# A change to a kernel

A Trainium2 kernel in raw Bass. Each change is traced through the code before it is run; then its result is given, and at the end why.

## The inputs

From the reference program:

~~~python
kernel_name = 'mk_adj_resnorm_d4_adj_256_762a5c'
~~~

The reference program's inputs, by name, type and shape:

~~~text
x: float32 [2708, 256]
adj: float32 [2708, 2708]
L0_gnn_gat_W: float32 [3, 256, 256]
L0_gnn_gat_a: float32 [3, 512, 1]
L0_gnn_edge_Wih: float32 [768, 256]
L0_gnn_edge_Whh: float32 [768, 256]
L0_gnn_edge_bih: float32 [768]
L0_gnn_edge_bhh: float32 [768]
L0_gnn_node_Wih: float32 [768, 256]
L0_gnn_node_Whh: float32 [768, 256]
L0_gnn_node_bih: float32 [768]
L0_gnn_node_bhh: float32 [768]
L1_gnn_W: float32 [256, 256]
L1_gnn_b: float32 [256]
L2_gnn_W: float32 [2, 256, 128]
L2_gnn_a: float32 [2, 256, 1]
L3_gnn_W: float32 [256, 256]
L3_gnn_a_src: float32 [4, 64]
L3_gnn_a_dst: float32 [4, 64]
L3_gnn_bias: float32 [256]
~~~

## The kernel

This version passes the check below. Parts that the changes do not touch are left out, as marked.

~~~python
from contextlib import ExitStack, contextmanager
import numpy as np
import concourse.bass as bass
from concourse import mybir
F32 = mybir.dt.float32
BF16 = mybir.dt.bfloat16
ALU = mybir.AluOpType
ACT = mybir.ActivationFunctionType
AX_X = mybir.AxisListType.X
RMAX = bass.bass_isa.ReduceOp.max
P = 128
N = 2708
D = 256
KD = D // P
T = -(-N // P)
TAIL = N - (T - 1) * P
RPC = 4
W = RPC * P
CH = -(-T // RPC)
WL = N - (CH - 1) * W
QUADS = T // 4
H0, H2, H3 = 3, 2, 4
C2, C3 = D // H2, D // H3
NEG = -1e30
EPS = 1e-5
SLOPE = 0.2
class Unit:
    def __init__(self, c, last, n, tile, slot, k, diag, end):
        self.c, self.last, self.n, self.tile, self.slot, self.k, self.diag, self.end = c, last, n, tile, slot, k, diag, end
        self.q = slot % 2
        self.kp = TAIL if (isinstance(tile, int) and tile == T - 1) else P
        self.w = WL if last else W
        self.rows = [P] * RPC if not last else [P, TAIL]
        uses = 6 if slot < 2 else 5
        per = 32 if last else 16
        self.loaded = 16 * uses * c + per * (k + 1)
        self.loaded1 = 16 * (uses * c + k + 1)
        self.first = last or (isinstance(k, int) and k == 0)
    def slot_free(self):
        return self.n + 3 if (self.first and self.slot < 2) else self.n + 1
def sweep_chunks(eng, body):
    with eng.Fori(0, CH - 1) as c:
        body(c, False)
    body(CH - 1, True)
def sweep_units(eng, c, last, step):
# ... lines 46 to 74 left out
def tile_pairs(eng, step, links=None, chain=None):
    with eng.Fori(0, T // 2 - 1) as g:
        with (chain.loop(g, T // 2 - 1, 2 * links) if chain else ExitStack()):
            for q in range(2):
                step(g * 2 + q, q, P)
    for q in range(2):
        ins = step(T - 2 + q, q, P if q == 0 else TAIL)
    return ins
class Chain:
    def __init__(self, eng, sem):
        self.eng, self.sem, self.base, self.local = eng, sem, 0, 0
    def __call__(self, ins):
        ins.then_inc(self.sem, 1)
        self.local += 1
        self.eng.wait_ge(self.sem, self.base + self.local)
    @contextmanager
    def loop(self, turn, turns, links):
        before = self.base + self.local
# ... lines 93 to 96 left out
FULL = ((P, slice(0, T - 1)), (TAIL, slice(T - 1, T)))
def build(nc, x, adj, gat_W, gat_a, e_Wih, e_Whh, e_bih, e_bhh, n_Wih, n_Whh, n_bih, n_bhh,
          W1, b1, W2, a2, W3, a_src, a_dst, b3, out):
    V, S, G, PE = nc.vector, nc.scalar, nc.gpsimd, nc.tensor
    e_rows = nc.dram_tensor("e_rows", (H0, T * P), F32).ap()
    m_rows = nc.dram_tensor("m_rows", (H0, T * P), F32).ap()
    r2_rows = nc.dram_tensor("r2_rows", (H2, T * P), F32).ap()
# ... lines 104 to 110 stand in the diff
        def sb(*shape, dt=F32):
            n = int(np.prod(shape))
            words = n if dt == F32 else (n + 1) // 2
            a = arena[:, top[0]:top[0] + words]
            top[0] += words + words % 2
            assert top[0] <= ARENA, top[0]
            if dt != F32:
                a = a.bitcast(dt)
            if len(shape) > 1:
                names = "abcd"[:len(shape)]
                a = a.rearrange(f"p ({' '.join(names)}) -> p {' '.join(names)}", **dict(zip(names, shape)))
            return a
        def sem(name):
            return ctx.enter_context(nc.semaphore(name))
        ident = sb(P)
        noteye = sb(P)
        ones = sb(P)
        zrow = sb(W, dt=BF16)
        xnat = sb(T, D)
        dn = sb(T)
# ... lines 131 to 138 stand in the diff
        wcat3 = sb(KD, D + 2 * H3)
        w1T = sb(KD, D)
        b1_bc = sb(D)
# ... lines 142 to 144 left out
        rows_s = sb(P)
        smalls = sb(8, T * H3)
        sum_bc = sb(D)
# ... lines 148 to 154 stand in the diff
        a3_bc = sb(2, H3, C3)
        prod = sb(D * H0)
        w1n = sb(KD, D)
        top[0] = stage_base
# ... lines 159 to 171 left out
        top[0] = l0_base
# ... lines 173 to 176 left out
        top[0] = l0_base
# ... lines 178 to 182 left out
        top[0] = stage_base
# ... lines 184 to 187 left out
        top[0] = stage_base + T * (H0 * D + 2 * H0)
        sb(T, D)
        top[0] = l0_base
# ... lines 191 to 199 left out
        g_n = sb(D)
        g_d = sb(D)
        g_e = sb(D)
# ... lines 203 to 218 stand in the diff
        tmp = sb(T, D)
        tmp2 = sb(T, D)
        assert top[0] <= end_of_3
        def bank(i, n=1):
            return psum[:, i:i + n, :].rearrange("p b n -> p (b n)")
        psT = [bank(6), bank(7)]
        waits_seen = sem("waits_seen")
        loaded, x_again = sem("loaded"), sem("x_again")
# ... lines 227 to 239 stand in the diff
        mbc_in, c_arg = sem("mbc_in"), sem("c_arg")
        g_in, g_wps, g_wok = sem("g_in"), sem("g_wps"), sem("g_wok")
        g_staged, g_tps, g_tok, g_ready, g_pre, g_thok, g_tok2, g_nok = (
            sem(f"g_{s}") for s in ("staged", "tps", "tok", "ready", "pre", "thok", "tok2", "nok"))
        ln_var = [sem(f"ln_var{i}") for i in range(4)]
        ln_std = [sem(f"ln_std{i}") for i in range(4)]
        deg_in, deg_out = sem("deg_in"), sem("deg_out")
        h1_st, h1_ps, h1_ok, h1_mm, h1_done = (sem(f"h1_{s}") for s in ("st", "ps", "ok", "mm", "done"))
        cm_in = [sem(f"cm_in{i}") for i in range(2)]
# ... lines 249 to 258 stand in the diff
            barriers[name] = barriers.get(name, 0) + 1
            eng.drain().then_inc(stage_done, 1)
            eng.wait_ge(stage_done, 5 * barriers[name])
        def settle(eng):
            eng.sem_inc(waits_seen, 1)
        def load(eng, dst, src, s):
            eng.dma_start(dst, src).then_inc(s, 16)
# ... lines 266 to 268 left out
        def tl(a, t, nr):
            if isinstance(t, int):
                return a[0:nr, t, :]
            return a[0:nr, bass.ds(t, 1), :].rearrange("p a d -> p (a d)")
# ... lines 273 to 279 stand in the diff
                    "p (r d) -> p r d", r=RPC))
            V.tensor_copy(dst[:, c * RPC, :], acc[:, 0:width])
            return V.tensor_copy(dst[0:TAIL, c * RPC + 1, :], acc[0:TAIL, width:2 * width])
        def sp_blocks(sp, k):
            s = sw[k]
            def chunk(c, last):
                def step(u):
                    sp.wait_ge(s["transposed"], u.slot_free())
                    col = bass.ds(u.tile * P, u.kp)
                    if not last:
                        load(sp, blk_of(k)[:, u.slot, :, 0:u.kp],
                             adj[bass.ds(c * W, W), col].rearrange("(r p) n -> p r n", p=P), s["blk_in"][u.slot])
                    else:
                        for r, nr in enumerate(u.rows):
                            load(sp, blk_of(k)[0:nr, u.slot, r, 0:u.kp], adj[c * W + r * P:c * W + r * P + nr, col],
                                 s["blk_in"][u.slot])
# ... lines 296 to 299 left out
        def sp_rows(sp, k, dram, heads, bc):
            sp.wait_ge(rows[k][2], 1)
            load(sp, dram.rearrange("h (t p) -> (h t) p", p=P), rows_s[0:heads * T, :], rows[k][3])
            sp.wait_ge(rows[k][3], 16)
# ... lines 304 to 309 left out
        def _(sp):
# ... lines 311 to 326 left out
            diag = bass.AP(adj.tensor, 0, [[N + 1, P], [P * (N + 1), T - 1], [1, 1]])
            sp.dma_start(dn[:, 0:T - 1].unsqueeze(2), diag, allow_slow_non_contiguous=True).then_inc(loaded, 16)
            diag_tail = bass.AP(adj.tensor, (T - 1) * P * (N + 1), [[N + 1, TAIL], [1, 1]])
            sp.dma_start(dn[0:TAIL, T - 1:T], diag_tail, allow_slow_non_contiguous=True).then_inc(loaded, 16)
# ... lines 331 to 335 left out
            def row_tile(t, q, nr):
                sp.wait_ge(b_rowfree, t + 1)
                load(sp, arow[0:nr, q, :], adj[bass.ds(t * P, nr), :], b_in[q])
# ... lines 339 to 343 left out
            def chunk(c, last):
# ... lines 345 to 349 left out
                def step(u):
                    sp.wait_ge(s["transposed"], u.slot_free())
                    col = bass.ds(u.tile * P, u.kp)
                    if not last:
                        load(sp, blk[:, u.slot, :, 0:u.kp],
                             adj[bass.ds(c * W, W), col].rearrange("(r p) n -> p r n", p=P), s["blk_in"][u.slot])
                    else:
                        for r, nr in enumerate(u.rows):
                            load(sp, blk[0:nr, u.slot, r, 0:u.kp], adj[c * W + r * P:c * W + r * P + nr, col],
                                 s["blk_in"][u.slot])
# ... lines 360 to 386 left out
            def chunk3(c, last):
                w = WL if last else W
                def step(u):
                    sp.wait_ge(s["mask_ok"], u.slot_free())
                    load(sp, blk2[0:u.kp, u.slot].rearrange("p r n -> p (r n)")[:, 0:w],
                         adj[bass.ds(u.tile * P, u.kp), bass.ds(c * W, w)], s["blk_in"][u.slot])
# ... lines 393 to 397 left out
            sp.dma_start(out[(T - 1) * P:N, :], xnat[0:TAIL, T - 1, :]).then_inc(stored, 16)
            sp.wait_ge(stored, 32)
        def pool_diag(pool, k, what):
            s = sw[k]
            def chunk(c, last):
                nd = 4 if not last else 2
                def step(u):
                    if u.diag is None:
                        return
                    pool.wait_ge(s["blk_in"][u.slot], u.loaded)
                    r, nr = u.diag, u.rows[u.diag]
                    b = blk_of(k)[0:nr, u.slot, r, 0:nr]
                    mat = (noteye if what == ALU.mult else ident)[0:nr, 0:nr]
                    G.tensor_tensor(b, b, mat, what).then_inc(s["diag_ok"], 1)
# ... lines 412 to 419 left out
        def _(pool):
# ... lines 421 to 435 left out
            def row_tile(t, q, nr):
                pool.wait_ge(b_in[q], 8 * (t - q) + 16)
                b = arow[0:nr, q, bass.ds(t * P, nr)]
                G.tensor_tensor(b, b, noteye[0:nr, 0:nr], ALU.mult).then_inc(b_diag, 1)
# ... lines 440 to 443 left out
            def gate_tile(t, q, nr):
# ... lines 445 to 447 left out
                G.tensor_copy(st[0:nr, q, 2], tl(xnat, t, nr)).then_inc(g_staged, 1)
# ... lines 449 to 453 left out
            def maxima(i, heads):
                pool.wait_ge(cm_in[i], 1)
                G.partition_all_reduce(cmax[:, 0:heads], cpart[:, 0:heads], P, RMAX).then_inc(cm_ok[i], 1)
# ... lines 457 to 463 stand in the diff
            maxima(1, H3)
            s = sw["L3"]
            pool.sem_inc(s["mask_ok"], 4)
            def chunk3(c, last):
                w = WL if last else W
                def step(u):
                    pool.wait_ge(s["blk_in"][u.slot], u.loaded1)
                    pool.wait_ge(s["p_ok"], u.n * H3 + H3)
                    settle(pool)
                    G.tensor_scalar(msk[0:u.kp, u.q, 0:w], blk2[0:u.kp, u.slot].rearrange("p r n -> p (r n)")[:, 0:w],
                                    0.5, None, ALU.is_gt).then_inc(s["mask_ok"], 1)
# ... lines 475 to 478 left out
        def pe_project(pe, i, wcat, cols):
            staged, xt_ps, xt_ok, proj_ps, proj_ok = projs[i]
            pe.sem_inc(xt_ps, 2)
            def tile(t, q, nr):
# ... lines 483 to 488 left out
                for kk in range(KD):
                    for b, (lo, hi) in enumerate(splits(cols)):
                        last = PE.matmul(bank(2 * q + b)[0:nr, 0:hi - lo], xT[:, q, kk, 0:nr], wcat[:, kk, lo:hi],
# ... lines 492 to 497 stand in the diff
        def splits(cols):
            return [(0, cols)] if cols <= 512 else [(0, 512), (512, cols)]
        def pe_rows(k, src, heads):
            PE.transpose(bank(5)[0:heads * T, 0:P], src, ident[:, :]).then_inc(rows[k][1], 1)
        def transposes(pe, k, u, c, last):
            s = sw[k]
            if u.diag is None or k == "L1":
                pe.wait_ge(s["blk_in"][u.slot], u.loaded)
            else:
                pe.wait_ge(s["diag_ok"], (c * 4 + u.diag + 1))
# ... lines 508 to 511 left out
        def pe_sweep(pe, k, nbanks, psT_free, products, tr=True):
            s = sw[k]
            if tr:
                pe.sem_inc(s["transposed"], 4)
            pe.sem_inc(s["mm_done"], 2)
            def chunk(c, last):
                pe.wait_ge(s["acc_free"], c + 1)
# ... lines 519 to 524 left out
                def step(u):
                    products(u)
                sweep_ahead(pe, c, last, front, step)
            sweep_chunks(pe, chunk)
        def accumulate(u, mms):
            for i, (o, b, l, r) in enumerate(mms):
                ins = PE.matmul(o, l, r, start=False, stop=False, skip_group_check=True)
            return ins
        def unit_done(u, ins, s, nbanks):
            if u.end:
                for b in range(nbanks):
                    ins = PE.matmul(bank(b), zrow[0:1, 0:P], zrow[0:1, :], start=False, stop=True)
            ins.then_inc(s["mm_done"], 1)
        @block.tensor
        def _(pe):
            pe.wait_ge(const_ok, 1)
            pe.wait_ge(loaded, 16 * (2 + 4 * KD + 8))
# ... lines 542 to 545 left out
            ins.then_inc(w1T_ok, 1)
# ... lines 547 to 550 left out
            def free_A(u):
                pe.wait_ge(s["at_ok"], u.n + 1)
            def products_A(u):
                rhs_x = xnat[0:u.kp, u.tile, :] if isinstance(u.tile, int) else \
                    xnat[0:u.kp, bass.ds(u.tile, 1), :].rearrange("p a d -> p (a d)")
                pe.wait_ge(s["at_ok"], u.n + 3)
# ... lines 557 to 559 left out
                mms = []
# ... lines 561 to 572 left out
            def free_C(u):
                pe.wait_ge(s["p_ok"], u.n * H0 + H0)
            def products_C(u):
                for h in range(H0):
                    pe.wait_ge(s["p_ok"], 2 * H0 + u.n * H0 + h + 1)
                    rhs_h = hW[0:u.kp, bass.ds(u.tile, 1), h * D:(h + 1) * D].rearrange("p a d -> p (a d)")
                    mms = [(bank(0, 6)[0:nr, (r * H0 + h) * D:(r * H0 + h + 1) * D], (r * H0 + h) // 2,
# ... lines 580 to 598 left out
            pe.sem_inc(g_tps, 2)
            def gate_tile(t, q, nr):
# ... lines 601 to 609 left out
                for g in range(2):
# ... lines 611 to 613 left out
                    for kk in range(KD):
# ... lines 615 to 618 left out
                        ins = PE.matmul(nh[:, D:2 * D], Hh, wh[:, kk, 2 * D:3 * D], start=False, stop=kk == 1,
                                        skip_group_check=True)
# ... lines 621 to 623 left out
            stage_end(pe, "pe")
            s = sw["L1"]
            def free_1(u):
# ... lines 627 to 634 stand in the diff
            pe_sweep(pe, "L1", 2, free_1, products_1)
            stage_end(pe, "pe")
            pe.sem_inc(h1_ps, 2)
# ... lines 638 to 652 left out
            pe.wait_ge(fg_ok[0], 1)
            pe_rows("r2", smalls[:, 6, 0:H2 * T], H2)
            s2 = sw["L2"]
# ... lines 656 to 673 stand in the diff
            stage_end(pe, "pe")
            pe.wait_ge(fg_ok[1], 1)
# ... lines 676 to 698 stand in the diff
            def tile(t, q, nr):
                act.wait_ge(xt_ps, t + 1)
                settle(act)
                S.copy(xs[0:nr, q, :], tl(xnat, t, nr)).then_inc(staged, 1)
# ... lines 703 to 705 left out
            act.sem_inc(proj_ps, 2)
            tile_pairs(act, tile)
        def act_rows(act, k, heads):
            act.wait_ge(rows[k][1], 1)
            S.copy(rows_s[0:heads * T, :], bank(5)[0:heads * T, 0:P]).then_inc(rows[k][2], 1)
# ... lines 711 to 713 left out
        def act_copy_sweep(act, k, dst):
            s = sw[k]
            act.sem_inc(s["at_ok"], 2)
            def chunk(c, last):
                def step(u):
                    act.wait_ge(s["transposed"], u.n + 5)
                    act.wait_ge(s["mm_done"], u.n + 1)
# ... lines 721 to 736 stand in the diff
        @block.scalar
        def _(act):
            act.wait_ge(w1T_ok, 1)
            S.copy(w1T.rearrange("p k f -> p (k f)"), bank(4)[:, 0:KD * D])
            stage_end(act, "act")
            act_project(act, 0)
            stage_end(act, "act")
# ... lines 744 to 754 stand in the diff
                    settle(act)
                    S.activation(srow[0:nr, sl, :], srow[0:nr, sl, :], ACT.Exp, bias=col(negm, h, t, nr),
                                 accum_out=col(den, h, t, nr)).then_inc(b_exp, 1)
            tile_pairs(act, row_tile)
# ... lines 759 to 761 left out
            def chunk(c, last):
                def step(u):
                    act.wait_ge(c_arg, u.n + 2)
                    S.activation(E[0:u.kp, u.q, :, 0:u.w], E[0:u.kp, u.q, :, 0:u.w], ACT.Exp).then_inc(s["y_ok"], 1)
# ... lines 766 to 769 left out
            for i in range(4):
                for kk in range(KD):
                    for g0 in (0, 3):
                        act.wait_ge(g_wps, n + 1)
                        S.copy(g_wT[:, i, kk, g0 * P:(g0 + 3) * P], bank(n % 4)[:, 0:3 * P]).then_inc(g_wok, 1)
                        n += 1
            act.sem_inc(g_tok, 1)
            def gate_tile(t, q, nr):
                act.wait_ge(g_tps, t + 3)
                act.wait_ge(g_ready, 2 * t + 1)
                S.copy(sT[:, q].rearrange("p j k n -> p (j k) n")[:, :, 0:nr],
                       bank(4, 2)[:, 0:3 * D].rearrange("p (i n) -> p i n", n=P)[:, :, 0:nr]).then_inc(g_tok, 1)
                for g in range(2):
                    act.wait_ge(g_pre, 2 * t + g + 3)
                    S.activation(g_th[0:nr], g_rz[0:nr], ACT.Tanh, scale=0.5).then_inc(g_thok, 1)
                    act.wait_ge(g_tok2, 2 * t + g + 1)
                    S.activation(g_n[0:nr], g_t[0:nr], ACT.Tanh).then_inc(g_nok, 1)
            act.sem_inc(g_ready, 3)
# ... lines 788 to 795 left out
            def tile1(t, q, nr):
                act.wait_ge(h1_ps, t + 1)
                settle(act)
                S.copy(xs[0:nr, q, :], tl(raw1, t, nr)).then_inc(h1_st, 1)
# ... lines 800 to 802 left out
            act.sem_inc(h1_mm, 2)
# ... lines 804 to 808 left out
            def factors(i, heads):
                act.wait_ge(fg_in[i], 1)
# ... lines 811 to 817 stand in the diff
                ins = S.activation(tmp[0:nr, ts], tmp[0:nr, ts], ACT.Exp)
            ins.then_inc(elu_ok, 1)
            act_std(act, 2)
            stage_end(act, "act")
            act_project(act, 2)
# ... lines 823 to 829 stand in the diff
        def dve_project(dve, i, dst, cols):
            staged, xt_ps, xt_ok, proj_ps, proj_ok = projs[i]
            dve.sem_inc(proj_ok, 2)
            def tile(t, q, nr):
                dve.wait_ge(proj_ps, t + 3)
                for b, (lo, hi) in enumerate(splits(cols)):
                    ins = V.tensor_copy(dst[0:nr, bass.ds(t, 1), lo:hi].rearrange("p a d -> p (a d)"),
                                        bank(2 * q + b)[0:nr, 0:hi - lo])
                ins.then_inc(proj_ok, 1)
            tile_pairs(dve, tile)
# ... lines 840 to 850 stand in the diff
            link(V.reciprocal(rstd, rstd))
            def scale(t, q, nr):
                return V.tensor_scalar(tl(xnat, t, nr), tl(xnat, t, nr), mv[0:nr, bass.ds(t, 1), 0], rstd[0:nr, bass.ds(t, 1)],
                                ALU.subtract, ALU.mult)
            link(tile_pairs(dve, scale))
        def head_vector(link, wv, av, dst):
            _, hh, ff = wv.shape
# ... lines 858 to 860 left out
        def node_sum(dve, link, i):
            link(V.tensor_reduce(part, proj[:, 0:T - 1, 0:D].rearrange("p t d -> p d t"), AX_X, ALU.add))
            V.tensor_tensor(part[0:TAIL], part[0:TAIL], proj[0:TAIL, T - 1, 0:D], ALU.add).then_inc(sx_in[i], 1)
            dve.wait_ge(sx_ok[i], 1)
            V.tensor_copy(sum_bc, bank(4)[:, 0:D])
# ... lines 866 to 872 stand in the diff
            dve.wait_ge(loaded, 16 * (2 + 4 * KD + 8))
            for kk in range(KD):
                w0 = wcat0[:, kk, 0:H0 * D].rearrange("p (h f) -> p h f", h=H0)
                w2 = wcat2[:, kk, 0:D].rearrange("p (h f) -> p h f", h=H2)
# ... lines 877 to 896 left out
            dve.sem_inc(s["acc_free"], 1)
            def chunkA(c, last):
                def step(u):
                    dve.wait_ge(s["at_ok"], u.n + 3)
                    dve.wait_ge(s["mm_done"], u.n + 1)
                    V.tensor_scalar(Mp[0:u.kp, u.q, 0:u.w], AT[0:u.kp, u.q, 0:u.w], 0.0, None, ALU.is_gt)
                    V.tensor_scalar(Mm[0:u.kp, u.q, 0:u.w], AT[0:u.kp, u.q, 0:u.w], 0.0, None, ALU.is_lt
                                    ).then_inc(s["mask_ok"], 1)
                sweep_units(dve, c, last, step)
                dve.wait_ge(s["mm_done"], (c + 1) * T + 2)
                empty(c, last, bank(0, 2), D, ns)
                empty(c, last, bank(2), 18, E18.rearrange("p t s h -> p t (s h)")).then_inc(s["acc_free"], 1)
            sweep_chunks(dve, chunkA)
            dve.wait_ge(s["acc_free"], CH + 1)
# ... lines 911 to 917 left out
            dve.wait_ge(rows["e"][4], 16 * H0)
            dve.sem_inc(b_rowfree, 2)
            dve.sem_inc(b_exp, 2)
            def row_tile(t, q, nr):
                dve.wait_ge(b_diag, t + 1)
                dve.wait_ge(b_sum, t + 1)
                link(V.tensor_scalar(mbias[0:nr, :], arow[0:nr, q, :], 0.0, NEG, ALU.is_le, ALU.mult))
                dve.sem_inc(b_rowfree, 1)
                for h in range(H0):
                    sl = (q * H0 + h) % 2
                    dve.wait_ge(b_exp, H0 * t + h + 1)
                    settle(dve)
                    link(V.tensor_tensor_reduce(out=srow[0:nr, sl, :], in0=mbias[0:nr, :], in1=e_bc[0:nr, h, :], scale=1.0,
                                                scalar=3 * NEG, op0=ALU.add, op1=ALU.max, accum_out=mrow[0:nr, sl:sl + 1]))
                    V.tensor_scalar(col(negm, h, t, nr), mrow[0:nr, sl:sl + 1], -1.0, None, ALU.mult).then_inc(b_negm, 1)
# ... lines 933 to 939 left out
            dve.sem_inc(s["acc_free"], 1)
            dve.sem_inc(s["p_ok"], 2 * H0)
            dve.sem_inc(c_arg, 1)
            def chunkC(c, last):
# ... lines 944 to 950 left out
                def step(u):
                    dve.wait_ge(s["transposed"], u.n + 5)
                    dve.wait_ge(s["mm_done"], u.n + 1)
                    dve.wait_ge(s["y_ok"], u.n + 1)
                    for h in range(H0):
                        V.tensor_tensor(PA[0:u.kp, u.q, h, 0:u.w], E[0:u.kp, u.q, h, 0:u.w],
                                        psT[u.q][0:u.kp, 0:u.w], ALU.mult).then_inc(s["p_ok"], 1)
                sweep_ahead(dve, c, last, exponents, step)
                dve.wait_ge(s["mm_done"], (c + 1) * T + 2)
                sizes = [P] * RPC if not last else [P, TAIL]
# ... lines 961 to 971 left out
                ins.then_inc(s["acc_free"], 1)
# ... lines 973 to 977 left out
            dve.sem_inc(g_pre, 2)
# ... lines 979 to 984 left out
            def gate_tile(t, q, nr):
                X = tl(xnat, t, nr)
                for g in range(2):
                    dve.wait_ge(g_ready, 2 * t + g + 4)
                    V.tensor_tensor(g_rz[0:nr], bank(2 * g)[0:nr], g_brz[0:nr, g], ALU.add)
                    V.tensor_tensor(g_nh[0:nr], bank(2 * g + 1)[0:nr], g_bnh[0:nr, g], ALU.add).then_inc(g_pre, 1)
# ... lines 991 to 1009 left out
            link(V.tensor_scalar(zero, rowsum, 0.0, None, ALU.is_equal))
            dve.sem_inc(deg_in, 1)
            dve.wait_ge(deg_out, 1)
            link(V.tensor_tensor(rowsum, rowsum, zero, ALU.add))
# ... lines 1014 to 1020 stand in the diff
            stage_end(dve, "dve")
            s1 = sw["L1"]
            dve.sem_inc(s1["acc_free"], 1)
            def chunk1(c, last):
                dve.wait_ge(s1["mm_done"], (c + 1) * T + 2)
                empty(c, last, bank(0, 2), D, raw1).then_inc(s1["acc_free"], 1)
            sweep_chunks(dve, chunk1)
            stage_end(dve, "dve")
            dve.sem_inc(h1_done, 2)
# ... lines 1030 to 1033 left out
            def tile1(t, q, nr):
# ... lines 1035 to 1037 left out
                dve.sem_inc(h1_done, 1)
# ... lines 1039 to 1041 left out
            for i, (heads, cf) in enumerate(((H2, C2), (H3, C3))):
# ... lines 1043 to 1048 left out
                sm = lambda j: smalls[:, j, 0:heads * T].rearrange("p (h t) -> p h t", h=heads)
# ... lines 1050 to 1054 left out
                link(V.tensor_reduce(cpart[:, 0:heads], sm(0)[:, :, 0:T - 1], AX_X, ALU.max))
                V.tensor_tensor(cpart[0:TAIL, 0:heads], cpart[0:TAIL, 0:heads], sm(0)[0:TAIL, :, T - 1], ALU.max
                                ).then_inc(cm_in[i], 1)
# ... lines 1058 to 1081 stand in the diff
                            dve.wait_ge(s["transposed"], u.n + 5)
                            V.tensor_scalar(msk[0:u.kp, u.q, 0:u.w], psT[u.q][0:u.kp, 0:u.w], 0.0, None, ALU.is_gt
                                            ).then_inc(s["mask_ok"], 1)
                            dve.wait_ge(s["mask_ok"], u.n + 3)
# ... lines 1086 to 1129 stand in the diff
                    for nr, ts in FULL:
                        a, b = tmp[0:nr, ts], tmp2[0:nr, ts]
                        link(V.tensor_scalar(b, a, 0.0, -1.0, ALU.max, ALU.add))
                        link(V.tensor_tensor(xnat[0:nr, ts], xnat[0:nr, ts], b, ALU.add))
# ... lines 1134 to 1147 left out
_OUT = (N, D)
# ... lines 1149 to 1151 left out
def kernel(**inputs):
# ... lines 1153 to 1156 left out
    for name in _NAMES:
        a = np.ascontiguousarray(inputs[name])
        arrays[f"in_{name}"] = a
        args.append(nc.dram_tensor(f"in_{name}", a.shape, mybir.dt.from_np(a.dtype), kind="ExternalInput").ap())
    args.append(nc.dram_tensor("out_x", _OUT, F32, kind="ExternalOutput").ap())
# ... lines 1162 to 1164 left out
~~~

## The check

Each version is built for the chip and then run in the instruction-level simulator with its race detector on. The run must end, and the outputs must be finite and agree with the reference within bounds. A version can fail by a data race, a semaphore race, a deadlock, NaN or inf, wrong values, a read of memory that it has not written, or a refusal by the build. The simulator fills memory that was never written with NaN and refuses most reads of bytes that still belong to an earlier tile.

## Change 1, to the kernel above

~~~diff
--- before.py
+++ after.py
@@ -104,7 +104,7 @@
     r3_rows = nc.dram_tensor("r3_rows", (H3, T * P), F32).ap()
     heads2 = nc.dram_tensor("heads2", (H2 * N, C2), F32).ap()
     with ExitStack() as ctx:
-        ARENA = 51 * 1024
+        ARENA = 53000
         arena = ctx.enter_context(nc.sbuf_tensor("arena", [P, ARENA], F32))
         psum = ctx.enter_context(nc.psum_tensor("banks", [P, 8, 512], F32))
         top = [0]
@@ -131,8 +131,7 @@
         rowsum = sb(T)
         mv = sb(T, 2)
         rstd = sb(T)
-        bnst = sb(2, 6)
-        bnag = sb(2, 2)
+        bnst = sb(T, 6)
         mrow = sb(2)
         wcat0 = sb(KD, H0 * D + 2 * H0)
         wcat2 = sb(KD, D + 2 * H2)
@@ -148,7 +147,6 @@
         part = sb(D)
         cpart = sb(H3)
         cmax = sb(H3)
-        minus_one = sb(1)
         stage_base = top[0]
         a0_bc = sb(H0, 2, D)
         a2_bc = sb(H2, 2, C2)
@@ -203,16 +201,24 @@
         g_out = sb(2, D)
         assert top[0] <= l0_base + 4 * RPC * P + H0 * W + 4 * H0 * W, top[0]
         top[0] = stage_base
-        rhs = sb(T * H3 * (C3 + 1))
-        raw = sb(T * H3 * (C3 + 1))
+        xd = sb(T, D)
+        raw1 = sb(T, D)
         proj = sb(T, D + 2 * H3)
         blk2 = sb(4, RPC, P)
         msk = sb(2, W, dt=BF16)
+        stage_w = sb(2, H3 * (C3 + 1))
+        S2 = sb(H2, W)
+        den2 = sb(T, H2)
         free_from = top[0]
         r_bc = sb(H3, N)
         Y = sb(2, H3, W)
         PM = sb(2, H3, W)
         end_of_3 = top[0]
+        top[0] = stage_base
+        rawT2 = sb(H2, N)
+        top[0] = stage_base
+        rawT3 = sb(H3, N)
+        assert top[0] <= stage_base + 2 * T * D
         top[0] = free_from
         AT2 = sb(2, W)
         top[0] = free_from
@@ -227,13 +233,14 @@
         const_ok = sem("const_ok")
         stage_done = sem("stage_done")
         dve_link, act_link, pool_link = sem("dve_link"), sem("act_link"), sem("pool_link")
-        wa_ok, w1T_ok = sem("wa_ok"), sem("w1T_ok")
+        w1T_ok = sem("w1T_ok")
         projs = [[sem(f"l{l}_{s}") for s in ("staged", "xt_ps", "xt_ok", "proj_ps", "proj_ok")] for l in (0, 2, 3)]
         rows = {k: [None] + [sem(f"{k}_{s}") for s in ("ps", "sb", "dram", "bc")] for k in ("e", "m", "r2", "r3")}
+        steps = dict(A="transposed diag_ok at_ok mask_ok", C="transposed diag_ok y_ok p_ok", L1="transposed at_ok",
+                     L2="transposed diag_ok mask_ok y_ok p_ok", L3="mask_ok y_ok p_ok")
         sw = {k: dict(blk_in=[sem(f"{k}_blk_in{i}") for i in range(4)],
-                      **{s: sem(f"{k}_{s}") for s in ("transposed", "diag_ok", "at_ok", "mask_ok", "mm_done", "acc_free",
-                                                      "y_ok", "p_ok")})
-              for k in ("A", "C", "L1", "L2", "L3")}
+                      **{s: sem(f"{k}_{s}") for s in (names + " mm_done acc_free").split()})
+              for k, names in steps.items()}
         b_in = [sem(f"b_in{i}") for i in range(2)]
         b_diag, b_rowfree, b_s, b_negm, b_exp = (sem(f"b_{s}") for s in ("diag", "rowfree", "s", "negm", "exp"))
         b_sum = sem("b_sum")
@@ -249,10 +256,14 @@
         cm_ok = [sem(f"cm_ok{i}") for i in range(2)]
         fg_in = [sem(f"fg_in{i}") for i in range(2)]
         fg_ok = [sem(f"fg_ok{i}") for i in range(2)]
+        neg_ok, den_zero = sem("neg_ok"), sem("den_zero")
         elu_in, elu_ok = sem("elu_in"), sem("elu_ok")
         sx_in = [sem(f"sx_in{i}") for i in range(2)]
         sx_ok = [sem(f"sx_ok{i}") for i in range(2)]
         stored = sem("stored")
+        den_dve, den_pool, den_out, den_ps = (sem(f"den_{s}") for s in ("dve", "pool", "out", "ps"))
+        back_ps = [sem(f"back_ps{i}") for i in range(2)]
+        back_ok = [sem(f"back_ok{i}") for i in range(2)]
         h2_made, h2_out, h2_back = sem("h2_made"), sem("h2_out"), sem("h2_back")
         barriers = {}
         def stage_end(eng, name):
@@ -273,7 +284,6 @@
         def col(a, h, t, nr):
             return a[0:nr, h, bass.ds(t, 1)]
         degs = rowsum
-        raw1 = raw[:, 0:T * D].rearrange("p (t d) -> p t d", t=T)
         def empty(c, last, acc, width, dst):
             if not last:
                 return V.tensor_copy(dst[:, bass.ds(c * RPC, RPC), :], acc[:, 0:RPC * width].rearrange(
@@ -457,7 +467,31 @@
             G.memset(smalls.rearrange("p a b -> p (a b)"), 0.0)
             stage_end(pool, "pool")
             maxima(0, H2)
-            pool_diag(pool, "L2", ALU.add)
+            s = sw["L2"]
+            pool.sem_inc(den_pool, 2)
+            def chunk2(c, last):
+                def diagonal(u):
+                    pool.wait_ge(s["blk_in"][u.slot], u.loaded)
+                    nr = u.rows[u.diag]
+                    b = blk2[0:nr, u.slot, u.diag, 0:nr]
+                    G.tensor_tensor(b, b, ident[0:nr, 0:nr], ALU.add).then_inc(s["diag_ok"], 1)
+                def step(u):
+                    if last and u.diag is not None:
+                        diagonal(u)
+                    pool.wait_ge(den_pool, u.n + 2)
+                    pool.wait_ge(s["p_ok"], 2 * H2 + u.n * H2 + 1)
+                    G.tensor_tensor(S2[0:u.kp, 0, 0:u.w], S2[0:u.kp, 0, 0:u.w], PM[0:u.kp, u.q, 0, 0:u.w], ALU.add
+                                    ).then_inc(den_pool, 1)
+                if not last:
+                    for v in range(4):
+                        diagonal(Unit(c, last, c * T + v, c * 4 + v, v, 0, v, False))
+                pool.wait_ge(den_ps, c + 1)
+                settle(pool)
+                G.memset(S2[:, 0, :], 0.0).then_inc(pool_link, 1)
+                pool.wait_ge(pool_link, c + 2)
+                settle(pool)
+                sweep_units(pool, c, last, step)
+            sweep_chunks(pool, chunk2)
             stage_end(pool, "pool")
             stage_end(pool, "pool")
             stage_end(pool, "pool")
@@ -492,6 +526,15 @@
                                          start=kk == 0, stop=kk == KD - 1)
                 last.then_inc(proj_ps, 1)
             tile_pairs(pe, tile)
+        def pe_back(pe, i, src, heads, m):
+            for t in range(T):
+                nr = P if t < T - 1 else TAIL
+                if t >= 4:
+                    pe.wait_ge(back_ok[i], t - 3)
+                for h in range(heads):
+                    ins = PE.transpose(bank(t % 4)[0:nr, h * m:(h + 1) * m], src[0:m, h, t * P:t * P + nr],
+                                       ident[0:m, 0:m])
+                ins.then_inc(back_ps[i], 1)
         def pe_sums(pe, i):
             pe.wait_ge(sx_in[i], 1)
             PE.matmul(bank(4)[:, 0:D], ones, part, start=True, stop=True).then_inc(sx_ok[i], 1)
@@ -627,8 +670,7 @@
                 pe.wait_ge(s["at_ok"], u.n + 1)
             def products_1(u):
                 pe.wait_ge(s["at_ok"], u.n + 3)
-                r1 = rhs[:, 0:T * D].rearrange("p (t d) -> p t d", t=T)[0:u.kp, bass.ds(u.tile, 1), :].rearrange(
-                    "p a d -> p (a d)")
+                r1 = xd[0:u.kp, bass.ds(u.tile, 1), :].rearrange("p a d -> p (a d)")
                 unit_done(u, accumulate(u, [(bank(0, 2)[0:nr, r * D:(r + 1) * D], r // 2,
                                              AT2[0:u.kp, u.q, r * P:r * P + nr], r1)
                                             for r, nr in enumerate(u.rows)]), s, 2)
@@ -656,18 +698,24 @@
             def free_2(u):
                 pe.wait_ge(s2["mask_ok"], u.n + 1)
             def products_2(u):
-                pe.wait_ge(s2["p_ok"], 2 * H2 + u.n * H2 + H2)
-                v = rhs[:, 0:T * H2 * (C2 + 1)].rearrange("p (t h c) -> p t h c", t=T, h=H2)
-                mms = []
                 for h in range(H2):
-                    rh = v[0:u.kp, bass.ds(u.tile, 1), h, :].rearrange("p a c -> p (a c)")
-                    for r, nr in enumerate(u.rows):
-                        i = r * H2 + h
-                        mms.append((bank(i // 3)[0:nr, (i % 3) * (C2 + 1):(i % 3 + 1) * (C2 + 1)], i // 3,
-                                    PM[0:u.kp, u.q, h, r * P:r * P + nr], rh))
-                unit_done(u, accumulate(u, mms), s2, 3)
-            pe_sweep(pe, "L2", 3, free_2, products_2)
-            stage_end(pe, "pe")
+                    pe.wait_ge(s2["p_ok"], 2 * H2 + u.n * H2 + h + 1)
+                    ins = PE.matmul(bank(h)[:, 0:u.w], stage_w[0:u.kp, u.q, h * C2:(h + 1) * C2],
+                                    PM[0:u.kp, u.q, h, 0:u.w], start=False, stop=False)
+                unit_done(u, ins, s2, H2)
+                if u.end:
+                    pe.wait_ge(den_dve, (u.c + 1) * T)
+                    pe.wait_ge(den_pool, (u.c + 1) * T + 2)
+                    pe.wait_ge(den_out, u.c + 1)
+                    for h in range(H2):
+                        for r, nr in enumerate(u.rows):
+                            i = r * H2 + h
+                            ins = PE.matmul(bank(4)[0:nr, i:i + 1], S2[:, h, r * P:r * P + nr], ones[:, 0:1], start=True,
+                                            stop=True)
+                    ins.then_inc(den_ps, 1)
+            pe_sweep(pe, "L2", H2, free_2, products_2)
+            stage_end(pe, "pe")
+            pe_back(pe, 0, rawT2, H2, C2)
             stage_end(pe, "pe")
             pe_project(pe, 2, wcat3, D + 2 * H3)
             pe_sums(pe, 1)
@@ -676,23 +724,14 @@
             pe_rows("r3", smalls[:, 6, 0:H3 * T], H3)
             s3 = sw["L3"]
             def products_3(u):
-                v = rhs.rearrange("p (t h c) -> p t h c", t=T, h=H3)
-                mms = []
                 for h in range(H3):
-                    rh = v[0:u.kp, bass.ds(u.tile, 1), h, :].rearrange("p a c -> p (a c)")
-                    for r, nr in enumerate(u.rows):
-                        i = r * H3 + h
-                        mms.append((bank(i // 7)[0:nr, (i % 7) * (C3 + 1):(i % 7 + 1) * (C3 + 1)], i // 7,
-                                    PM[0:u.kp, u.q, h, r * P:r * P + nr], rh, h))
-                seen = -1
-                for i, (o, b, l, rr, h) in enumerate(mms):
-                    if h != seen:
-                        pe.wait_ge(s3["p_ok"], 2 * H3 + u.n * H3 + h + 1)
-                        seen = h
-                    ins = PE.matmul(o, l, rr, start=False, stop=False, skip_group_check=True)
-                unit_done(u, ins, s3, 3)
-            pe_sweep(pe, "L3", 3, None, products_3, tr=False)
-            stage_end(pe, "pe")
+                    pe.wait_ge(s3["p_ok"], 2 * H3 + u.n * H3 + h + 1)
+                    ins = PE.matmul(bank(h)[0:C3 + 1, 0:u.w], stage_w[0:u.kp, u.q, h * (C3 + 1):(h + 1) * (C3 + 1)],
+                                    PM[0:u.kp, u.q, h, 0:u.w], start=False, stop=False)
+                unit_done(u, ins, s3, H3)
+            pe_sweep(pe, "L3", H3, None, products_3, tr=False)
+            stage_end(pe, "pe")
+            pe_back(pe, 1, rawT3, H3, C3 + 1)
             stage_end(pe, "pe")
         def act_project(act, i):
             staged, xt_ps, xt_ok, proj_ps, proj_ok = projs[i]
@@ -721,16 +760,18 @@
                     S.copy(dst[0:u.kp, u.q, 0:u.w], psT[u.q][0:u.kp, 0:u.w]).then_inc(s["at_ok"], 1)
                 sweep_units(act, c, last, step)
             sweep_chunks(act, chunk)
-        def act_ratio_sweep(act, k, heads, Gc):
+        def act_ratio_sweep(act, k, heads, sm):
             s = sw[k]
             act.wait_ge(rows["r2" if k == "L2" else "r3"][4], 16 * heads)
+            act.wait_ge(neg_ok, 1 if k == "L2" else 2)
             def chunk(c, last):
                 def step(u):
                     for h in range(heads):
                         act.wait_ge(s["p_ok"], u.n * heads + h + 1)
                         settle(act)
                         S.activation(Y[0:u.kp, u.q, h, 0:u.w], r_bc[0:u.kp, h, bass.ds(c * W, u.w)], ACT.Relu,
-                                     bias=minus_one[0:u.kp, :], scale=Gc[0:u.kp, bass.ds(u.tile + h * T, 1)]
+                                     bias=sm[0:u.kp, 3, bass.ds(u.tile + h * T, 1)],
+                                     scale=sm[0:u.kp, 5, bass.ds(u.tile + h * T, 1)]
                                      ).then_inc(s["y_ok"], 1)
                 sweep_units(act, c, last, step)
             sweep_chunks(act, chunk)
@@ -744,11 +785,15 @@
             act_copy_sweep(act, "A", AT)
             stage_end(act, "act")
             act_rows(act, "e", H0)
-            def row_tile(t, q, nr):
+            def row_sum(t, q, nr):
                 act.wait_ge(b_diag, t + 1)
                 settle(act)
                 S.activation(arow[0:nr, q, :], arow[0:nr, q, :], ACT.Copy, accum_out=rowsum[0:nr, bass.ds(t, 1)]
                              ).then_inc(b_sum, 1)
+            row_sum(0, 0, P)
+            def row_tile(t, q, nr):
+                if not (isinstance(t, int) and t == T - 1):
+                    row_sum(t + 1, 1 - q, P if not isinstance(t, int) else TAIL)
                 for h in range(H0):
                     sl = (q * H0 + h) % 2
                     act.wait_ge(b_negm, H0 * t + h + 1)
@@ -811,7 +856,7 @@
                 S.activation(smalls[:, 4:7, 0:heads * T], smalls[:, 0:3, 0:heads * T], ACT.Exp).then_inc(fg_ok[i], 1)
             factors(0, H2)
             act_rows(act, "r2", H2)
-            act_ratio_sweep(act, "L2", H2, smalls[:, 5])
+            act_ratio_sweep(act, "L2", H2, smalls)
             stage_end(act, "act")
             act.wait_ge(elu_in, 1)
             for nr, ts in FULL:
@@ -823,7 +868,7 @@
             stage_end(act, "act")
             factors(1, H3)
             act_rows(act, "r3", H3)
-            act_ratio_sweep(act, "L3", H3, smalls[:, 5])
+            act_ratio_sweep(act, "L3", H3, smalls)
             stage_end(act, "act")
             act_std(act, 3)
             stage_end(act, "act")
@@ -840,11 +885,12 @@
             dve.wait_ge(proj_ok, T + 2)
         def dve_norm(dve, link, i):
             def stats(t, q, nr):
-                link(V.bn_stats(bnst[0:nr, q, :], tl(xnat, t, nr)))
-                settle(dve)
-                link(V.bn_aggr(bnag[0:nr, q, :], bnst[0:nr, q, :]))
-                return V.tensor_copy(mv[0:nr, bass.ds(t, 1), :].rearrange("p a m -> p (a m)"), bnag[0:nr, q, :])
-            link(tile_pairs(dve, stats, 2, link))
+                return V.bn_stats(bnst[0:nr, bass.ds(t, 1), :].rearrange("p a m -> p (a m)"), tl(xnat, t, nr))
+            link(tile_pairs(dve, stats))
+            for t in range(T):
+                nr = P if t < T - 1 else TAIL
+                ins = V.bn_aggr(mv[0:nr, t, :], bnst[0:nr, t, :])
+            link(ins)
             V.tensor_scalar(rstd[:, 0:T - 1], mv[:, 0:T - 1, 1], EPS, None, ALU.add)
             V.tensor_scalar(rstd[0:TAIL, T - 1:T], mv[0:TAIL, T - 1:T, 1], EPS, None, ALU.add).then_inc(ln_var[i], 1)
             dve.wait_ge(ln_std[i], 1)
@@ -866,7 +912,6 @@
         @block.vector
         def _(dve):
             link = Chain(dve, dve_link)
-            V.memset(minus_one, -1.0)
             V.memset(rstd, 1.0)
             V.memset(rowsum, 1.0)
             dve.wait_ge(const_ok, 1)
@@ -1014,7 +1059,7 @@
             link(V.reciprocal(rowsum, rowsum))
             link(V.tensor_scalar(zero, zero, -1.0, 1.0, ALU.mult, ALU.add))
             link(V.tensor_tensor(rowsum, rowsum, zero, ALU.mult))
-            r1v = rhs[:, 0:T * D].rearrange("p (t d) -> p t d", t=T)
+            r1v = xd
             def by_degree(t, q, nr):
                 V.tensor_scalar(tl(r1v, t, nr), tl(xnat, t, nr), rowsum[0:nr, bass.ds(t, 1)], None, ALU.mult)
             tile_pairs(dve, by_degree)
@@ -1058,24 +1103,24 @@
                 dve.wait_ge(cm_ok[i], 1)
                 cb = cmax[:, 0:heads].unsqueeze(2).to_broadcast([P, heads, T])
                 link(V.tensor_tensor(sm(0), sm(0), cb, ALU.subtract))
-                V.tensor_scalar(sm(1), sm(0), -(1.0 - SLOPE), None, ALU.mult)
+                V.tensor_scalar(sm(1), sm(0), SLOPE, None, ALU.mult)
                 link(V.tensor_tensor(sm(2), sm(2), cb, ALU.add))
                 V.tensor_scalar(sm(2), sm(2), -(1.0 - SLOPE), None, ALU.mult).then_inc(fg_in[i], 1)
                 dve.wait_ge(fg_ok[i], 1)
-                rv = rhs[:, 0:T * heads * (cf + 1)].rearrange("p (t h c) -> p t h c", t=T, h=heads)
-                for h in range(heads):
-                    for nr, ts in FULL:
-                        nt = ts.stop - ts.start
-                        F_ = sm(4)[0:nr, h, ts].unsqueeze(2)
-                        V.tensor_copy(rv[0:nr, ts, h, cf:cf + 1], F_)
-                        ins = V.tensor_tensor(rv[0:nr, ts, h, 0:cf], proj[0:nr, ts, h * cf:(h + 1) * cf],
-                                              F_.to_broadcast([nr, nt, cf]), ALU.mult)
-                link(ins)
+                V.tensor_scalar(sm(3), sm(4), -1.0, None, ALU.mult).then_inc(neg_ok, 1)
+                dve.wait_ge(neg_ok, i + 1)
+                V.memset(stage_w.rearrange("p q m -> p (q m)"), 1.0)
+                if i == 0:
+                    dve.sem_inc(s["mask_ok"], 2)
+                    dve.sem_inc(den_out, 1)
+                    dve.sem_inc(den_ps, 1)
+                link(V.memset(cpart, 0.0))
                 dve.sem_inc(s["acc_free"], 1)
                 dve.sem_inc(s["p_ok"], 2 * heads)
-                if i == 0:
-                    dve.sem_inc(s["mask_ok"], 2)
-                rawv = raw[:, 0:T * heads * (cf + 1)].rearrange("p (t c) -> p t c", t=T)
+                width = cf if i == 0 else cf + 1
+                rawT = rawT2 if i == 0 else rawT3
+                sv = stage_w.rearrange("p q (h m) -> p q h m", h=H3) if i == 1 else \
+                    stage_w[:, :, 0:D].rearrange("p q (h m) -> p q h m", h=H2)
                 def chunk(c, last):
                     def step(u):
                         if i == 0:
@@ -1086,44 +1131,66 @@
                         else:
                             dve.wait_ge(s["mask_ok"], u.n + 5)
                         dve.wait_ge(s["mm_done"], u.n + 1)
+                        if i == 0:
+                            dve.wait_ge(den_pool, u.n + 1)
+                        V.tensor_copy(sv[0:u.kp, u.q, :, 0:cf], proj[0:u.kp, bass.ds(u.tile, 1), 0:D].rearrange(
+                            "p a (h c) -> p (a h) c", h=heads))
                         for h in range(heads):
                             dve.wait_ge(s["y_ok"], u.n * heads + h + 1)
-                            V.scalar_tensor_tensor(PM[0:u.kp, u.q, h, 0:u.w], Y[0:u.kp, u.q, h, 0:u.w], 1.0,
+                            V.scalar_tensor_tensor(PM[0:u.kp, u.q, h, 0:u.w], Y[0:u.kp, u.q, h, 0:u.w],
+                                                   smalls[0:u.kp, 4, bass.ds(u.tile + h * T, 1)],
                                                    msk[0:u.kp, u.q, 0:u.w], ALU.add, ALU.mult).then_inc(s["p_ok"], 1)
+                        if i == 0:
+                            dve.wait_ge(den_dve, u.n)
+                            dve.wait_ge(s["p_ok"], 2 * H2 + u.n * H2 + H2)
+                            V.tensor_tensor(S2[0:u.kp, 1, 0:u.w], S2[0:u.kp, 1, 0:u.w], PM[0:u.kp, u.q, 1, 0:u.w],
+                                            ALU.add).then_inc(den_dve, 1)
+                    if i == 0:
+                        dve.wait_ge(den_ps, c + 1)
+                        V.memset(S2[:, 1, :], 0.0).then_inc(den_zero, 1)
+                        dve.wait_ge(den_zero, c + 1)
+                        settle(dve)
                     sweep_units(dve, c, last, step)
                     dve.wait_ge(s["mm_done"], (c + 1) * T + 2)
-                    per = 512 // (cf + 1)
-                    sizes = [P] * RPC if not last else [P, TAIL]
-                    for r, nr in enumerate(sizes):
-                        h = 0
-                        while h < heads:
-                            ix = r * heads + h
-                            m = min(heads - h, per - ix % per)
-                            ins = V.tensor_copy(
-                                rawv[0:nr, bass.ds(c * RPC + r, 1), h * (cf + 1):(h + m) * (cf + 1)].rearrange(
-                                    "p a c -> p (a c)"),
-                                bank(ix // per)[0:nr, (ix % per) * (cf + 1):(ix % per + m) * (cf + 1)])
-                            h += m
+                    w = WL if last else W
+                    for h in range(heads):
+                        ins = V.tensor_copy(rawT[0:width, h, bass.ds(c * W, w)], bank(h)[0:width, 0:w])
                     ins.then_inc(s["acc_free"], 1)
+                    if i == 0:
+                        dve.wait_ge(den_ps, c + 2)
+                        empty(c, last, bank(4), H2, den2).then_inc(den_out, 1)
                 sweep_chunks(dve, chunk)
                 stage_end(dve, "dve")
-                r4 = rawv.rearrange("p t (h c) -> p t h c", h=heads)
                 zz = smalls[:, 7, 0:heads * T].rearrange("p (t h) -> p t h", h=heads)
                 dd = smalls[:, 3, 0:heads * T].rearrange("p (t h) -> p t h", h=heads)
                 t4 = tmp.rearrange("p t (h c) -> p t h c", h=heads)
+                u4 = tmp2.rearrange("p t (h c) -> p t h c", h=heads)
+                if i == 0:
+                    link(V.tensor_copy(dd, den2))
+                for t in range(T):
+                    nr = P if t < T - 1 else TAIL
+                    b4 = bank(t % 4)[0:nr, 0:heads * width].rearrange("p (h c) -> p h c", h=heads)
+                    dve.wait_ge(back_ps[i], t + 1)
+                    if i == 1:
+                        V.tensor_copy(dd[0:nr, t, :].unsqueeze(2), b4[:, :, cf:cf + 1])
+                    ins = V.tensor_copy(t4[0:nr, t], b4[:, :, 0:cf])
+                    ins.then_inc(back_ok[i], 1)
+                dve.wait_ge(back_ok[i], T)
                 for nr, ts in FULL:
                     nt = ts.stop - ts.start
-                    link(V.tensor_scalar(zz[0:nr, ts], r4[0:nr, ts, :, cf], 0.0, None, ALU.is_equal))
-                    link(V.scalar_tensor_tensor(dd[0:nr, ts], zz[0:nr, ts], float(N), r4[0:nr, ts, :, cf], ALU.mult,
-                                                ALU.add))
+                    link(V.tensor_scalar(zz[0:nr, ts], dd[0:nr, ts], 0.0, None, ALU.is_equal))
+                    link(V.scalar_tensor_tensor(dd[0:nr, ts], zz[0:nr, ts], float(N), dd[0:nr, ts], ALU.mult, ALU.add))
                     link(V.reciprocal(dd[0:nr, ts], dd[0:nr, ts]))
                     for h in range(heads):
                         mb = sum_bc[0:nr, h * cf:(h + 1) * cf].unsqueeze(1).to_broadcast([nr, nt, cf])
-                        link(V.tensor_tensor(t4[0:nr, ts, h], zz[0:nr, ts, h].unsqueeze(2).to_broadcast([nr, nt, cf]), mb,
-                                             ALU.mult))
-                        link(V.tensor_tensor(t4[0:nr, ts, h], t4[0:nr, ts, h], r4[0:nr, ts, h, 0:cf], ALU.add))
-                        link(V.tensor_tensor(t4[0:nr, ts, h], t4[0:nr, ts, h],
-                                             dd[0:nr, ts, h].unsqueeze(2).to_broadcast([nr, nt, cf]), ALU.mult))
+                        ins = V.tensor_tensor(u4[0:nr, ts, h], zz[0:nr, ts, h].unsqueeze(2).to_broadcast([nr, nt, cf]),
+                                              mb, ALU.mult)
+                    link(ins)
+                    link(V.tensor_tensor(tmp[0:nr, ts], tmp[0:nr, ts], tmp2[0:nr, ts], ALU.add))
+                    for h in range(heads):
+                        ins = V.tensor_tensor(t4[0:nr, ts, h], t4[0:nr, ts, h],
+                                              dd[0:nr, ts, h].unsqueeze(2).to_broadcast([nr, nt, cf]), ALU.mult)
+                    link(ins)
                 if i == 0:
                     dve.sem_inc(h2_made, 1)
                     dve.wait_ge(h2_back, 32)
~~~

### Trace

1. The diff in order.
 - ARENA goes from 52224 to 53000 words. `bnst` becomes `sb(T, 6)`; `bnag` and `minus_one` go.
 - `rhs`/`raw` become `xd`/`raw1`. New: `stage_w`, `S2`, `den2`, and `rawT2`/`rawT3` laid over `xd` and `raw1`.
 - `wa_ok` goes, the sweep semaphores are trimmed by `steps`, and `neg_ok`, `den_*`, `back_*` are added.
 - Pool `chunk2` does the L2 diagonals and sums head 0 into `S2[:,0]`.
 - PE gets `pe_back`, transposed products in banks 0..H-1, and denominators in bank 4.
 - ACT uses bias `sm[3]` and scale `sm[5]`, and runs `row_sum` one tile ahead.
 - DVE: batched norm statistics, new factors, staging, the `S2[:,1]` sum, `rawT` evacuation and a new normalisation.

2. Constants: T=22, TAIL=20, CH=6, W=512, WL=148.

3. Space. 53000 words are 212000 bytes. The Trainium skill's SBUF page gives 224 KiB less 16 KiB scratch, about 208 KiB, or about 212,800 bytes, so about 800 remain. From `stage_base`: 5632+5632+5808+2048+512+520+1024+44 = 21220, plus 10832+4096+4096 = 40244. The printed persistent buffers sum to about 11232, giving 51476 before the unprinted ones. Those lines are left out; about 1500 words are open to them, and nothing printed exceeds that. `rawT3` is 10832 against the asserted 11264.

4. Aliases. `rawT2` takes 5416 words inside `xd` (5632), last read by the L1 products, which a `stage_end` follows. `rawT3` reaches `raw1`, whose printed readers are in the h1 stage. `tmp` and `tmp2` start at `free_from`, past `stage_w`, `S2` and `den2`.

5. Semaphores. The sweeps lose 12 and `wa_ok` one, ten are added, so the total falls. Names used: L1 needs `transposed`, `at_ok`; L3 needs `mask_ok`, `y_ok`, `p_ok` with `tr=False`; A has `mask_ok`. No printed use lacks its key.

6. Is `row_sum` able to deadlock? At t=0 ACT runs `row_sum(1,1)`, which waits `b_diag >= 2`; SP needs `b_rowfree >= 2`, given at start. At a middle t=7, tile 8 needs `b_rowfree >= 9`, that is mbias of tiles 0..6. ACT finished the heads of tile 6 earlier, which required mbias 6. The buffer of tile 8 was last used by tile 6, so it is free. At t=20 (an int) `row_sum(21,1,TAIL)` runs; t=21 runs none. It closes.

7. Norm statistics. `bn_stats` writes slot t of `bnst`, `link` waits for the last one, then 22 `bn_aggr` run, tail on 20 rows, and `link(ins)` stands before `rstd` reads `mv`. The waits needed for each read-after-write are there.

8. Factors. Before: F·(1+relu(rG−1)) with G=exp(−0.8s), equal to max(F, F·G·r). Now sm5=exp(0.2s)=F·G and sm3=−F, so Y+F = max(F, F·G·r). `scalar_tensor_tensor` adds `smalls[.., 4, tile+h*T]` and multiplies by the mask. Is sm3 ready for ACT? `neg_ok` rises on that instruction, and ACT waits for 1, then 2. Equal values.

9. Pool L2, c=0. `pool.sem_inc(den_pool, 2)`; units n=0..3 wait `blk_in[v] >= 16`; the memset waits `den_ps >= 1`, the DVE increment. `pool_link >= 2` then assumes one earlier link; its lines are left out, so no finding rests there. Unit 0 waits `den_pool >= 2`, `p_ok >= 5`; unit 1 waits 3 and 7.

10. Can the diagonals-first order hang a later chunk? For c=1, slots 0..3 hold units 22..25. Their loads ask `transposed` 25, 26, 25, 26, reached by units 20 and 21 of chunk 0 (value 4+22=26). No chunk-1 progress is needed.

11. In the last chunk the diagonal of unit m follows the add of m−1, which needs p_ok of m−1, for which DVE needs `mm_done >= m`, products up to m−3. PE has two psT buffers, guarded by `free_2`; to avoid a cycle a transpose of m should not precede products m−3 in PE's order. `sweep_ahead` is left out, so it is assumed here that its lead stays within that. No cycle is visible.

12. PM reuse. DVE at n waits `mm_done >= n+1` (PE through n−2) and `den_pool >= n+1` (Pool through n−2). DVE's own read of head 1 at n−2 is covered by `den_dve` at n−1. `stage_w[q]` is rewritten after the same `mm_done` wait, and its copy completes before the `p_ok` that PE awaits.

13. S2 at a chunk end, c=0. PE waits `den_dve >= 22`, `den_pool >= 24`, `den_out >= 1`, runs eight one-column matmuls into bank 4, and `den_ps` becomes 2. DVE reads bank 4 at `den_ps >= 2`, and `den_out` becomes 2. Both memsets of c=1 wait `den_ps >= 2`. At c=5 the counts are 132, 134, 6 and `den_ps` 7. Could PE's increment overtake DVE's first one? No: `den_dve >= 22` comes after it in DVE order.

14. Bank 4 uses `start=True` per column. The Trainium skill's PSUM page says `first_mm` clears bits, not data, so earlier columns keep their sums. Column r*2+h matches `empty` with width 2.

15. The products open on the whole bank and add `[0:128,0:w]`, or `[0:65,0:w]` in L3; `nbanks` is 2 and 4, and banks 6, 7 are psT. `skip_group_check` is now absent. Full chunks of L2 match the opened region; the 148-column and 65-partition cases are subregions. The opening lines and the check's rule are not shown, so this remains a residual risk.

16. Staging for L3: `memset(stage_w, 1.0)` fills all 520 words and the copies write only columns 0:64 of each 65, so column 64 stays 1 and gives the denominator. Row 64 of the bank becomes column `cf` after `pe_back`.

17. `pe_back`: t=4 waits `back_ok >= 1` before bank 0 returns; t=21 waits 18. L3 columns end at 260, within one bank. The last slice is 2688..2708, written by c=5.

18. `tensor_copy(dd, den2)` also reads `den2[20:128, 21]`, which no den2 write fills. Does NaN reach an output, or is it unwritten memory? The offset, `stage_base`+21176 on, lies about 4150 words above where the layer-0 projection ends; were `arow` laid there, full 128-row tiles filled it. The layout lines are left out. Later operations take only `[0:TAIL]` of tile 21, and sm3 is rewritten in full for i=1, so the values go nowhere.

19. Normalisation: zz from dd, N added where zero, reciprocal, numerator plus zz·sum, times dd. The formula is the same as before, with a `link` at each dependence.

20. Weighing: the orders and values close. The riskiest new access is Pool reading `PM[.., q, 0]` while DVE rewrites that slot two units later; `dve.wait_ge(den_pool, u.n + 1)` closes it. Residual doubts are the stale `den2` rows and the group check. The forecast is a pass.

Verdict before the run: it passes the check (chance of passing: 77 in 100).

### Result

The version passed the check.

## Why change 1 passed

A near version deadlocked:

~~~text
DeadlockException: Deadlock detected!
simulate(): machine quiescent with 5 timeline(s) still parked — deadlock:
  The program has branches, so an instruction said to be still to come may never run.
  Core 0: DVE is stuck at I-12297 (FusedRegOps, just before kernel.py:882): l3_proj_ps (Sem122) is 2 and must be >= 3. PE I-4572 (Matmult, kernel.py:525) would add 1, but comes 8 instructions after I-4556, where PE is stuck; 3 more instructions would add to it.
[cut]
~~~

From that version to this one:

~~~diff
--- before.py
+++ after.py
@@ -717,5 +717,4 @@
             stage_end(pe, "pe")
             pe_back(pe, 0, rawT2, H2, C2)
-            stage_end(pe, "pe")
             stage_end(pe, "pe")
             pe_project(pe, 2, wcat3, D + 2 * H3)
~~~

The easiest place to break is the barrier count around the new `pe_back(pe, 0, rawT2, H2, C2)`. `stage_end` makes each engine wait for `5 * barriers[name]`, with one increment per call, so all five engines must call it equally often between the same pieces of work. After the L2 sweep, ACT calls it once, again after `act_std(act, 2)`, and again after `act_project(act, 2)`. Pool has three calls before `maxima(1, H3)`. PE matches: one before `pe_back`, the single one after it, and one after `pe_sums(pe, 1)`. With k calls before the L2 sweep's end, the targets are 5(k+1), 5(k+2) and 5(k+3).

The near version had a second `stage_end(pe, "pe")` after `pe_back`. PE's extra call waits for 5(k+3), while ACT and DVE are already in the projection. DVE then waits for `l3_proj_ps` at 3. It is 2, the value that `act.sem_inc(proj_ps, 2)` gives, and the projection Matmult that would add 1 comes 8 instructions after the point where PE is stuck. That I-4556 is the extra barrier's wait is likely; the message does not name it. The rule comes from the code.

On a chip. No chip run of this version is shown, and a pass in the simulator leaves that open.

The trace in hindsight. The forecast was right, but no step recounted the barriers per engine. Step 4 only leans on "a `stage_end` follows", and step 20 ranks the Pool read of `PM` as riskiest. Steps 9 to 13 did the useful work on the new L2 handshakes. The result settles for the checker the doubts on space (step 3), the missing group-check flag (15) and the stale `den2` rows (18). Steps 3, 9, 11, 15 and 18 rested partly on left-out lines, and step 18's placing of `arow` is a guess.

To carry over. When a change inserts work between whole-core barriers that count arrivals, list every engine's barrier calls between the same two stages and check that the numbers agree; one extra call on one engine can park it while other engines wait for its next product.
